# A change to a kernel

A Trainium2 kernel in Tile for eight cores. Each change is traced through the code before it is run; then its result is given, and at the end why.

## The inputs

From the reference program:

~~~python
kernel_name = 'mk_prb_d1_jaxref_r8_8ea115'
_drawn_inputs = setup_float32
def setup_float32(seed: int=0):
    np.random.seed(seed)
    _w = jnp.asarray
    def _L0_attn_setup():
        import jax, jax.numpy as jnp
        import numpy as np
        N_EMBD = 128
        N_HEAD = 16
        HEAD_DIM = N_EMBD // N_HEAD
        LATENT_DIM = N_EMBD // 2
        B, T = (4, 256)
        key = jax.random.key(0)
        ks = jax.random.split(key, 5)
        def init(k, fan_in, fan_out):
            bound = 1.0 / np.sqrt(fan_in)
            return jax.random.uniform(k, (fan_in, fan_out), jnp.float32, -bound, bound)
        return {'x': jax.random.normal(ks[0], (B, T, N_EMBD), jnp.float32), 'Wc_down': init(ks[1], N_EMBD, LATENT_DIM), 'Wq_up': init(ks[2], LATENT_DIM, N_EMBD), 'Wkv_up': init(ks[3], LATENT_DIM, 2 * HEAD_DIM), 'Wc_proj': init(ks[4], N_EMBD, N_EMBD)}
    _L0_attn_in = _L0_attn_setup()
    def _L0_ffn_setup():
        import jax, jax.numpy as jnp
        import numpy as np
        B, S, D, F, E, NS, K = (2, 128, 128, 512, 8, 8, 2)
        FS = F // NS
        key = jax.random.key(0)
        ks = jax.random.split(key, 8)
        scale = 0.02
        return {'hidden_states': jax.random.normal(ks[0], (B, S, D), jnp.float32), 'gate_W': jax.random.normal(ks[1], (E, D), jnp.float32) * scale, 'w1_e': jax.random.normal(ks[2], (E, D, F), jnp.float32) * scale, 'w3_e': jax.random.normal(ks[3], (E, D, F), jnp.float32) * scale, 'w2_e': jax.random.normal(ks[4], (E, F, D), jnp.float32) * scale, 'w1_s': jax.random.normal(ks[5], (NS, D, FS), jnp.float32) * scale, 'w3_s': jax.random.normal(ks[6], (NS, D, FS), jnp.float32) * scale, 'w2_s': jax.random.normal(ks[7], (NS, FS, D), jnp.float32) * scale}
    _L0_ffn_in = _L0_ffn_setup()
    _d = {'L0_attn_x': _L0_attn_in['x'], 'L0_attn_Wc_down': _L0_attn_in['Wc_down'], 'L0_attn_Wq_up': _L0_attn_in['Wq_up'], 'L0_attn_Wkv_up': _L0_attn_in['Wkv_up'], 'L0_attn_Wc_proj': _L0_attn_in['Wc_proj'], 'L0_ffn_gate_W': _L0_ffn_in['gate_W'], 'L0_ffn_w1_e': _L0_ffn_in['w1_e'], 'L0_ffn_w3_e': _L0_ffn_in['w3_e'], 'L0_ffn_w2_e': _L0_ffn_in['w2_e'], 'L0_ffn_w1_s': _L0_ffn_in['w1_s'], 'L0_ffn_w3_s': _L0_ffn_in['w3_s'], 'L0_ffn_w2_s': _L0_ffn_in['w2_s']}
    _x0 = _d['L0_attn_x']
    _d['L0_attn_x'] = jax.random.normal(jax.random.fold_in(jax.random.key(0), 1), (8, 512, 128), dtype=_x0.dtype)
    del _x0
    return _d
def setup_float32(seed=0):
    import zlib
    import numpy as np
    out = dict(_drawn_inputs(seed))
    spreads = {}
    factors = {'L0_attn_Wc_down': 2.803,
     'L0_attn_Wq_up': 8.0,
     'L0_attn_Wkv_up': 2.872,
     'L0_attn_Wc_proj': 2.883,
     'L0_ffn_gate_W': 8.0,
     'L0_ffn_w1_e': 8.0,
     'L0_ffn_w3_e': 8.0,
     'L0_ffn_w2_e': 8.0,
     'L0_ffn_w1_s': 8.0,
     'L0_ffn_w3_s': 8.0,
     'L0_ffn_w2_s': 8.0}
    for name, (base, spread) in spreads.items():
        noise = np.random.default_rng([zlib.crc32(name.encode()), seed]).standard_normal(out[name].shape)
        drawn = base * np.exp(spread * noise) if base else spread * noise
        out[name] = jnp.asarray(drawn.astype(out[name].dtype))
    for name, factor in factors.items():
        out[name] = (out[name] * factor).astype(out[name].dtype)
    return out
def setup_inputs():
    return {k: jnp.asarray(v).astype(jnp.bfloat16) for k, v in setup_float32(0).items()}
~~~

## The kernel

This version passes the check below.

~~~python
import numpy as np
import ml_dtypes
import concourse.bass as bass
import concourse.tile as tile
from concourse import mybir
F32 = mybir.dt.float32
BF = mybir.dt.bfloat16
ALU = mybir.AluOpType
ACTF = mybir.ActivationFunctionType
AX = mybir.AxisListType
CAP = 64
NS = 32
SHIFT = 55.0
SCALE = float(1.0 / np.sqrt(8.0))
def input_shard_spec():
    return {"L0_attn_x": (("core_a", "core_b", "hbm"), None, None)}
def _consts():
    p = np.arange(128)
    c = {}
    c["ident"] = np.eye(128)
    c["kmask"] = (p[:, None] // 8 == np.arange(16)[None, :]).astype(np.float64)
    s = np.arange(NS)
    c["cmask"] = np.where(s[None, :] > p[:, None], -1e30, 0.0)
    c["tri"] = (p[:, None] < p[None, :]).astype(np.float64)
    c["iota"] = np.tile(np.arange(1, CAP + 1), (128, 1))
    c["kone"] = np.tile(((p % 32 == 16) | (p % 32 == 17)).astype(np.float64)[None, :], (128, 1))
    names = list(c)
    offs, o = {}, 0
    for n in names:
        offs[n] = (o, c[n].shape[1])
        o += c[n].shape[1]
    b = np.concatenate([c[n] for n in names], axis=1).astype(ml_dtypes.bfloat16)
    f = np.zeros((128, 2), np.float32)
    f[:, 0] = np.where((p % 32 >= 8) & (p % 32 < 16), -1.0, 0.0)
    f[:, 1] = 1e-5
    return b, f, offs
def kernel(tc, ins, outs):
    nc = tc.nc
    x = ins["L0_attn_x"]
    wd, wq, wkv, wp = (ins["L0_attn_" + n] for n in ("Wc_down", "Wq_up", "Wkv_up", "Wc_proj"))
    gw = ins["L0_ffn_gate_W"]
    w1, w3, w2 = (ins["L0_ffn_" + n] for n in ("w1_e", "w3_e", "w2_e"))
    w1s, w3s, w2s = (ins["L0_ffn_" + n] for n in ("w1_s", "w3_s", "w2_s"))
    out = outs[0]
    cb, cf, offs = _consts()
    cb_d = nc.inline_tensor(cb, name="cb")
    cf_d = nc.inline_tensor(cf, name="cf")
    from contextlib import ExitStack
    es = ExitStack()
    with es:
        cp = es.enter_context(tc.sbuf_pool(name="cp", bufs=1))
        wk = es.enter_context(tc.sbuf_pool(name="wk", bufs=2))
        pp = es.enter_context(tc.sbuf_pool(name="pp", bufs=3))
        ps = es.enter_context(tc.psum_pool(name="ps", bufs=4))
        def m(shape=(128, 512), dt=F32):
            return ps.tile(list(shape), dt, tag="m", name="m")
        def big(shape):
            return ps.tile(list(shape), F32, tag="s2", name="s2", bufs=2)
        x_sb = cp.tile([128, 4, 128], BF, name="x_sb")
        nc.sync.dma_start(out=x_sb[:], in_=x[0].rearrange("(p i) d -> p i d", i=4))
        cbs = cp.tile([128, cb.shape[1]], BF, name="cbs")
        nc.sync.dma_start(out=cbs[:], in_=cb_d[:, :])
        wd_sb = cp.tile([128, 64], BF, name="wd_sb")
        nc.sync.dma_start(out=wd_sb[:], in_=wd[:, :])
        C = {n: cbs[:, o:o + w] for n, (o, w) in offs.items()}
        cfs = cp.tile([128, 2], F32, name="cfs")
        nc.sync.dma_start(out=cfs[:], in_=cf_d[:, :])
        wqkv = cp.tile([64, 144], BF, name="wqkv")
        nc.scalar.dma_start(out=wqkv[:, 0:128], in_=wq[:, :])
        nc.scalar.dma_start(out=wqkv[:, 128:144], in_=wkv[:, :])
        gw_sb = cp.tile([8, 128], BF, name="gw_sb")
        w1s_sb = cp.tile([128, 8, 64], BF, name="w1s_sb")
        w3s_sb = cp.tile([128, 8, 64], BF, name="w3s_sb")
        nc.sync.dma_start(out=w1s_sb[:], in_=w1s.rearrange("n d f -> d n f"))
        nc.sync.dma_start(out=w3s_sb[:], in_=w3s.rearrange("n d f -> d n f"))
        nc.sync.dma_start(out=gw_sb[:], in_=gw[:, :])
        w2s_sb = cp.tile([128, 4, 128], BF, name="w2s_sb")
        nc.sync.dma_start(out=w2s_sb[:], in_=w2s.rearrange("n f d -> (n f) d").rearrange("(p o) d -> p o d", o=4))
        wp_sb = cp.tile([128, 128], BF, name="wp_sb")
        nc.sync.dma_start(out=wp_sb[:], in_=wp[:, :])
        w1_sb = cp.tile([128, 8, 512], BF, name="w1_sb")
        w3_sb = cp.tile([128, 8, 512], BF, name="w3_sb")
        w2_sb = cp.tile([128, 8, 4, 128], BF, name="w2_sb")
        for q in range(4):
            e0, e1 = 2 * q, 2 * q + 2
            nc.sync.dma_start(out=w1_sb[:, e0:e1, :], in_=w1[e0:e1].rearrange("e d f -> d e f"))
            nc.sync.dma_start(out=w3_sb[:, e0:e1, :], in_=w3[e0:e1].rearrange("e d f -> d e f"))
        for q in range(4):
            e0, e1 = 2 * q, 2 * q + 2
            nc.sync.dma_start(out=w2_sb[:, e0:e1, :, :], in_=w2[e0:e1].rearrange("e (p o) d -> p e o d", o=4))
        eps = cp.tile([128, 1], F32, name="eps")
        nc.gpsimd.memset(eps[:], 1e-5)
        scr = cp.tile([128, 2], F32, name="scr")
        nc.vector.memset(scr[:], 1.0)
        nc.scalar.activation(out=scr[:, 0:1], in_=scr[:, 1:2], func=ACTF.Sqrt)
        dummy = cp.tile([128, 512], BF, name="dummy")
        nc.vector.memset(dummy[:], 0.0)
        ones = cp.tile([128, 128], BF, name="ones")
        nc.gpsimd.memset(ones[:], 1.0)
        one = cp.tile([1, 512], BF, name="one")
        nc.vector.memset(one[:], 1.0)
        warm = m()
        for _ in range(9):
            nc.tensor.matmul(warm[:], lhsT=dummy[:, 0:128], rhs=dummy[:], start=True, stop=True)
        negm = cp.tile([128, 4, 16, 32], BF, name="negm")
        nc.gpsimd.memset(negm[:], 0.0)
        nc.gpsimd.memset(negm[:, :, :, 17], -198.0)
        wqst = cp.tile([128, 2, 4, 4, 32], BF, name="wqst")
        nc.vector.memset(wqst[:], 0.0)
        wkst = cp.tile([128, 2, 4, 32], BF, name="wkst")
        nc.vector.memset(wkst[:], 0.0)
        kpad = cp.tile([128, 4, 512], BF, name="kpad")
        nc.gpsimd.memset(kpad[:], 0.0)
        va = cp.tile([128, 4, 9], BF, name="va")
        nc.gpsimd.memset(va[:], 1.0)
        st = cp.tile([128, 4, 6], F32, name="st")
        mv = cp.tile([128, 4, 2], F32, name="mv")
        for i in range(4):
            nc.vector.bn_stats(out=st[:, i, :], in_=x_sb[:, i, :])
        for i in range(4):
            nc.vector.bn_aggr(out=mv[:, i, :], in_=st[:, i, :])
        rstd = cp.tile([128, 4], F32, name="rstd")
        std = cp.tile([128, 4], F32, name="std")
        nc.scalar.activation(out=std[:], in_=mv[:, :, 1], func=ACTF.Sqrt, bias=eps[:], scale=1.0)
        nc.vector.reciprocal(rstd[:], std[:])
        def warmup(n, w=512):
            for _ in range(n):
                nc.tensor.matmul(warm[:, 0:w], lhsT=dummy[:, 0:128], rhs=dummy[:, 0:w], start=True, stop=True)
        wdT_ps = m((64, 128), BF)
        nc.tensor.transpose(wdT_ps[:], wd_sb[:], C["ident"])
        wdT = cp.tile([64, 128], BF, name="wdT")
        nc.scalar.copy(wdT[:], wdT_ps[:])
        warmup(4, 256)
        xnb = cp.tile([128, 4, 128], BF, name="xnb")
        xh = cp.tile([128, 512], BF, name="xh")
        xhp = xh[:].rearrange("c (p i) -> c i p", i=4)
        xts = []
        for ii in range(2):
            xt_ps = m((128, 2, 128), BF)
            xts.append(xt_ps)
            for i in (2 * ii, 2 * ii + 1):
                nc.vector.tensor_scalar(xnb[:, i, :], x_sb[:, i, :], mv[:, i, 0:1], rstd[:, i:i + 1], op0=ALU.subtract, op1=ALU.mult)
                nc.tensor.transpose(xt_ps[:, i % 2, :], xnb[:, i, :], C["ident"])
        warmup(2, 256)
        wf_ps = m((128, 144))
        nc.tensor.matmul(wf_ps[:], lhsT=wdT[:], rhs=wqkv[:], start=True, stop=True)
        wf = cp.tile([128, 2, 144], BF, name="wf")
        nc.scalar.copy(wf[:, 0, :], wf_ps[:])
        wkrep = cp.tile([128, 16, 8], BF, name="wkrep")
        nc.scalar.copy(wkrep[:], wf[:, 0, None, 128:136].to_broadcast([128, 16, 8]))
        for ii in range(2):
            nc.scalar.copy(xhp[:, 2 * ii:2 * ii + 2, :], xts[ii][:])
        q_ps = m()
        nc.tensor.matmul(q_ps[:], lhsT=wf[:, 0, 0:128], rhs=xh[:], start=True, stop=True)
        kr_ps = m((128, NS))
        nc.tensor.matmul(kr_ps[:], lhsT=wkrep[:].rearrange("l h d -> l (h d)"), rhs=xh[:, 0:NS], start=True, stop=True)
        qt = cp.tile([128, 512], BF, name="qt")
        nc.scalar.copy(qt[:], q_ps[:])
        kbd = cp.tile([128, 16, NS], BF, name="kbd")
        nc.vector.tensor_tensor(kbd[:], C["kmask"][:, :, None].to_broadcast([128, 16, NS]),
                                kr_ps[:, None, :].to_broadcast([128, 16, NS]), op=ALU.mult)
        qa = cp.tile([128, 4, 512], BF, name="qa")
        kk = cp.tile([128, 512], BF, name="kk")
        nc.vector.tensor_tensor(wf[:, 1, :], wf_ps[:], wf[:, 0, :], op=ALU.subtract)
        for z in range(2):
            for r in range(2):
                nc.vector.tensor_copy(wkst[:, z, :, 8 * r:8 * r + 8], wf[:, z, None, 128:136].to_broadcast([128, 4, 8]))
                nc.gpsimd.tensor_copy(wqst[:, z, :, :, 8 * r:8 * r + 8], wf[:, z, 0:128].rearrange("l (g j d) -> l g j d", g=4, j=4))
        warmup(3)
        def sample(g):
            sm = m((128, 4, 4, NS))
            for i in range(4):
                nc.tensor.matmul(sm[:, i, :, :], lhsT=qt[:, i * 128:(i + 1) * 128], rhs=kbd[:, 4 * g:4 * g + 4, :], start=True, stop=(i > 0))
                if i == 0:
                    nc.tensor.matmul(sm[:, 0, :, :], lhsT=C["ident"], rhs=C["cmask"][:, None, :].to_broadcast([128, 4, NS]), start=False, stop=True)
            nc.vector.tensor_reduce(out=negm[:, :, 4 * g:4 * g + 4, 16], in_=sm[:], axis=AX.X, op=ALU.max, negate=True)
        def stack(g):
            qg = m()
            for z in range(2):
                nc.tensor.matmul(qg[:], lhsT=wqst[:, z, g, :, :].rearrange("l j c -> l (j c)"), rhs=xh[:], start=(z == 0), stop=False)
            for i in range(4):
                nc.tensor.matmul(qg[:, i * 128:(i + 1) * 128], lhsT=negm[:, i, 4 * g:4 * g + 4, :].rearrange("p j c -> p (j c)"),
                                 rhs=C["ident"], start=False, stop=(i == 3))
            (nc.scalar.copy if g == 0 else nc.vector.tensor_copy)(qa[:, g, :], qg[:])
        sample(0)
        k_ps = big((128, 2, 512))[:, 0, :]
        for z in range(2):
            nc.tensor.matmul(k_ps, lhsT=wkst[:, z, :, :].rearrange("l j c -> l (j c)"), rhs=xh[:], start=(z == 0), stop=False)
        nc.tensor.matmul(k_ps, lhsT=C["kone"][0:1, :], rhs=one[:], start=False, stop=True)
        kh = cp.tile([128, 512], BF, name="kh")
        nc.scalar.copy(kh[:], k_ps)
        nc.scalar.activation(out=scr[:, 0:1], in_=kh[:, 0:1], func=ACTF.Exp)
        warmup(2)
        stack(0)
        nc.vector.scalar_tensor_tensor(kk[:], kh[:], cfs[:, 0:1], k_ps, op0=ALU.mult, op1=ALU.add)
        for j in range(4):
            r = slice(32 * j, 32 * j + 32)
            nc.vector.tensor_copy(kpad[r, j, :], kk[r, :])
        hs = cp.tile([128, 4, 512], BF, name="hs")
        w1f = w1s_sb[:].rearrange("d n f -> d (n f)").rearrange("d (p o) -> d p o", o=4)
        w3f = w3s_sb[:].rearrange("d n f -> d (n f)").rearrange("d (p o) -> d p o", o=4)
        def shared():
            for o in range(4):
                gp, up_ = m(), m()
                nc.tensor.matmul(gp[:], lhsT=w1f[:, :, o], rhs=xh[:], start=True, stop=True)
                nc.tensor.matmul(up_[:], lhsT=w3f[:, :, o], rhs=xh[:], start=True, stop=True)
                th = wk.tile([128, 512], BF, tag="sg", name="sg")
                nc.scalar.activation(out=th[:], in_=gp[:], func=ACTF.Tanh, scale=0.5)
                t = wk.tile([128, 512], BF, tag="st", name="st")
                nc.vector.scalar_tensor_tensor(t[:], th[:], 1.0, gp[:], op0=ALU.add, op1=ALU.mult)
                nc.vector.scalar_tensor_tensor(hs[:, o, :], t[:], 0.03125, up_[:], op0=ALU.mult, op1=ALU.mult)
                yield
        yt = cp.tile([128, 4, 128], BF, name="yt")
        rla = cp.tile([128, 4, 4, 4], F32, name="rla")
        probs = {}
        def scores(g):
            pa, pb = [], []
            probs[g] = (pa, pb, [])
            def score(dst, j, b, t0):
                n = dst.shape[-1]
                nc.tensor.matmul(dst, lhsT=kpad[:, j, b * 128:(b + 1) * 128], rhs=qa[:, g, t0:t0 + n], start=True, stop=True)
            for jp in range(2):
                for kind in range(2):
                    s2 = big((128, 2, 512))
                    for jj in range(2):
                        j = 2 * jp + jj
                        if kind == 0:
                            score(s2[:, jj, :], j, 0, 0)
                        else:
                            score(s2[:, jj, 0:384], j, 1, 128)
                            score(s2[:, jj, 384:512], j, 3, 384)
                    p = pp.tile([128, 2, 512], BF, tag="pa%d" % kind, name="p", bufs=6)
                    nc.scalar.activation(out=p[:], in_=s2[:], func=ACTF.Exp, scale=SCALE)
                    for a in ((0,) if kind == 0 else (0, 384)):
                        nc.gpsimd.affine_select(out=p[:, :, a:a + 128], in_=p[:, :, a:a + 128], compare_op=ALU.is_ge, fill=0.0, base=0,
                                                pattern=[[0, 2], [1, 128]], channel_multiplier=-1)
                    (pa if kind == 0 else pb).append(p)
                    yield
            s2 = big((128, 4, 256))
            for j in range(4):
                score(s2[:, j, :], j, 2, 256)
            pc = pp.tile([128, 4, 256], BF, tag="pc", name="pc", bufs=3)
            nc.scalar.activation(out=pc[:], in_=s2[:], func=ACTF.Exp, scale=SCALE)
            nc.gpsimd.affine_select(out=pc[:, :, 0:128], in_=pc[:, :, 0:128], compare_op=ALU.is_ge, fill=0.0, base=0,
                                    pattern=[[0, 4], [1, 128]], channel_multiplier=-1)
            probs[g][2].append(pc)
            yield
        def attend(g):
            pa, pb, pcs = probs.pop(g)
            y = m((128, 4, 4, 9))
            for j in range(4):
                A, B = pa[j // 2][:, j % 2, :], pb[j // 2][:, j % 2, :]
                for i in range(4):
                    for b in range(i + 1):
                        if b == 0:
                            w = A[:, i * 128:(i + 1) * 128]
                        elif b == 1:
                            w = B[:, (i - 1) * 128:i * 128]
                        elif b == 2:
                            w = pcs[0][:, j, (i - 2) * 128:(i - 1) * 128]
                        else:
                            w = B[:, 384:512]
                        nc.tensor.matmul(y[:, i, j, :], lhsT=w, rhs=va[:, b, :], start=(b == 0), stop=(b == i))
                yield
            rl = rla[:, g, :, :]
            nc.vector.reciprocal(rl, y[:, :, :, 8])
            flg = fl[:, 16 * g:16 * g + 16].rearrange("p (i j) -> p i j", i=4)
            nc.vector.tensor_scalar(flg, rl, 1e34, None, op0=ALU.is_gt)
            nc.vector.scalar_tensor_tensor(flg, rl, 1e-36, flg, op0=ALU.is_lt, op1=ALU.add)
            if g == 3:
                warmup(3)
                nc.tensor.matmul(f_ps, lhsT=ones[:, 0:1], rhs=fl[:], start=True, stop=True)
                nc.vector.tensor_reduce(out=fli[:], in_=f_ps, axis=AX.X, op=ALU.max)
            nc.vector.tensor_tensor(yt[:, :, 32 * g:32 * g + 32].rearrange("p i (j d) -> p i j d", j=4), y[:, :, :, 0:8],
                                    rla[:, g, :, :, None].to_broadcast([128, 4, 4, 8]), op=ALU.mult)
        h = cp.tile([128, 8, 2, 4, 128], BF, name="h")
        obs = cp.tile([128, 4, 4, 128], BF, name="obs")
        w1v = w1_sb[:].rearrange("d e (p o) -> d e p o", o=4)
        w3v = w3_sb[:].rearrange("d e (p o) -> d e p o", o=4)
        fl = cp.tile([128, 96], BF, name="fl")
        fli = cp.tile([1, 1], mybir.dt.int32, name="fli")
        def up(es, hf, silu, tags="m"):
            for n, e in enumerate(es):
                rhs = xg[:, e, 2 * hf:2 * hf + 2, :].rearrange("p i c -> p (i c)")
                if tags[n % len(tags)] == "s":
                    gu = big((128, 2, 4, 128))
                    gu = (gu[:, 0, :, :], gu[:, 1, :, :])
                else:
                    gu = (m((128, 4, 128))[:], m((128, 4, 128))[:])
                for k, w in enumerate((w1v, w3v)):
                    for o in range(4):
                        nc.tensor.matmul(gu[k][:, o, :], lhsT=w[:, e, :, o], rhs=rhs, start=True, stop=True)
                sg = wk.tile([128, 4, 128], BF, tag="sg", name="sg")
                hd = h[:, e, hf, :, :]
                if silu:
                    nc.scalar.activation(out=sg[:], in_=gu[0], func=ACTF.Silu)
                    nc.vector.scalar_tensor_tensor(hd, sg[:], 2.0, gu[1], op0=ALU.mult, op1=ALU.mult)
                else:
                    nc.scalar.activation(out=sg[:], in_=gu[0], func=ACTF.Tanh, scale=0.5)
                    t = wk.tile([128, 4, 128], BF, tag="st", name="st")
                    nc.vector.scalar_tensor_tensor(t[:], sg[:], 1.0, gu[0], op0=ALU.add, op1=ALU.mult)
                    nc.vector.tensor_tensor(hd, t[:], gu[1], op=ALU.mult)
                yield
        def down(hf, qq):
            o_ps = m((128, 2, 2, 128))
            for q in range(2):
                for i in range(2):
                    for o in range(4):
                        for z in range(2):
                            e = 4 * qq + 2 * q + z
                            nc.tensor.matmul(o_ps[64 * z:64 * z + 64, q, i, :], lhsT=h[:, e, hf, o, 64 * i:64 * i + 64], rhs=w2_sb[:, e, o, :], start=(o == 0), stop=(o == 3))
            q0, i0 = 2 * qq, 2 * hf
            nc.vector.tensor_tensor(obs[:, q0:q0 + 2, i0:i0 + 2, :], o_ps[:], gsl[:, q0:q0 + 2, i0:i0 + 2, None].to_broadcast([128, 2, 2, 128]), op=ALU.mult)
        def mix(*its):
            its = list(its)
            while its:
                its = [it for it in its if next(it, "end") != "end"]
        from itertools import chain
        gates = cp.tile([128, 4, 8], BF, name="gates")
        disp = cp.tile([128, 4, 8, CAP], BF, name="disp")
        xg = cp.tile([128, 8, 4, CAP], BF, name="xg")
        cmb = cp.tile([128, 4, 4, 128], BF, name="cmb")
        pos = cp.tile([128, 4, 8], BF, name="pos")
        def route():
            xrT_ps = m((128, 512), BF)
            for i in range(4):
                nc.tensor.transpose(xrT_ps[:, i * 128:(i + 1) * 128], x_sb[:, i, :], C["ident"])
            xrT = cp.tile([128, 512], BF, name="xrT")
            nc.vector.tensor_copy(xrT[:], xrT_ps[:])
            gt_ps = m((128, 8), BF)
            nc.tensor.transpose(gt_ps[:], gw_sb[:], C["ident"][0:8, 0:8])
            gwt = cp.tile([128, 8], BF, name="gwt")
            nc.vector.tensor_copy(gwt[:], gt_ps[:])
            lg_ps = m((128, 5, 8))
            for i in range(4):
                nc.tensor.matmul(lg_ps[:, i, :], lhsT=xrT[:, i * 128:(i + 1) * 128], rhs=gwt[:], start=True, stop=True)
            nc.tensor.matmul(lg_ps[:, 4, :], lhsT=ones[:], rhs=gwt[:], start=True, stop=True)
            gs = cp.tile([128, 4, 8], F32, name="gs")
            nc.vector.tensor_tensor(gs[:], mv[:, :, 0:1].to_broadcast([128, 4, 8]), lg_ps[:, None, 4, :].to_broadcast([128, 4, 8]), op=ALU.mult)
            lg = cp.tile([128, 4, 8], F32, name="lg")
            nc.vector.tensor_tensor(lg[:], lg_ps[:, 0:4, :], gs[:], op=ALU.subtract)
            nc.vector.tensor_tensor(lg[:], lg[:], rstd[:, :, None].to_broadcast([128, 4, 8]), op=ALU.mult)
            top = cp.tile([128, 4, 8], F32, name="top")
            for i in range(4):
                nc.vector.max(out=top[:, i, :], in_=lg[:, i, :])
            sel = cp.tile([128, 4, 8], BF, name="sel")
            nc.vector.tensor_tensor(sel[:], lg[:], top[:, :, 1:2].to_broadcast([128, 4, 8]), op=ALU.is_ge)
            pos_ps = m((128, 4, 8))
            nc.tensor.matmul(pos_ps[:].rearrange("p i e -> p (i e)"), lhsT=C["tri"], rhs=sel[:].rearrange("p i e -> p (i e)"), start=True, stop=True)
            nc.vector.scalar_tensor_tensor(pos[:], pos_ps[:], 1.0, sel[:], op0=ALU.add, op1=ALU.mult)
            ex = cp.tile([128, 4, 8], F32, name="ex")
            nc.vector.tensor_tensor(ex[:], lg[:], top[:, :, 0:1].to_broadcast([128, 4, 8]), op=ALU.subtract)
            nc.scalar.activation(out=ex[:], in_=ex[:], func=ACTF.Exp)
            sume = cp.tile([128, 4], F32, name="sume")
            nc.vector.tensor_reduce(out=sume[:], in_=ex[:], axis=AX.X, op=ALU.add)
            nc.vector.reciprocal(sume[:], sume[:])
            nc.vector.scalar_tensor_tensor(ex[:], ex[:], 0.25, sel[:], op0=ALU.mult, op1=ALU.mult)
            nc.vector.tensor_tensor(gates[:], ex[:], sume[:, :, None].to_broadcast([128, 4, 8]), op=ALU.mult)
        def values():
            v_ps = m((128, 4, 8))
            for i in range(4):
                for z in range(2):
                    nc.tensor.matmul(v_ps[:, i, :], lhsT=xh[:, i * 128:(i + 1) * 128], rhs=wf[:, z, 136:144], start=(z == 0), stop=(z == 1))
            nc.vector.tensor_copy(va[:, :, 0:8], v_ps[:])
        def gather(i):
            nc.vector.tensor_tensor(disp[:, i, :, :], C["iota"][:, None, :].to_broadcast([128, 8, CAP]),
                                    pos[:, i, :, None].to_broadcast([128, 8, CAP]), op=ALU.is_equal)
            xg_ps = m()
            nc.tensor.matmul(xg_ps[:], lhsT=xnb[:, i, :], rhs=disp[:, i, :, :].rearrange("p e c -> p (e c)"), start=True, stop=True)
            nc.vector.tensor_copy(xg[:, :, i, :], xg_ps[:].rearrange("p (e c) -> p e c", e=8))
        gsl = cp.tile([128, 4, 4], F32, name="gsl")
        def slots():
            gs_ps = m((128, 4, 4, 2))
            for i in range(4):
                ct = m((128, 4, 128), BF)
                for q in range(4):
                    d = disp[:, i, 2 * q:2 * q + 2, :].rearrange("p e c -> p (e c)")
                    nc.tensor.transpose(ct[:, q, :], d, C["ident"])
                    nc.tensor.matmul(gs_ps[:, q, i, :], lhsT=d, rhs=gates[:, i, 2 * q:2 * q + 2], start=True, stop=True)
                nc.vector.tensor_copy(cmb[:, i, :, :], ct[:])
                yield
            for z in range(2):
                nc.vector.tensor_copy(gsl[64 * z:64 * z + 64, :, :], gs_ps[64 * z:64 * z + 64, :, :, z])
        s0, s1 = scores(0), scores(1)
        next(s0)
        next(s0)
        route()
        next(s0)
        next(s0)
        sample(1)
        stack(1)
        next(s0)
        next(s1)
        sample(2)
        stack(2)
        next(s1)
        values()
        next(s1)
        sample(3)
        stack(3)
        next(s1)
        gather(0)
        next(s1)
        gather(1)
        nc.vector.tensor_scalar(fl[:, 64:96], pos[:].rearrange("p i e -> p (i e)"), CAP + 0.5, None, op0=ALU.is_gt)
        def gathers():
            for i in (2, 3):
                gather(i)
                yield
        mix(scores(2), shared(), chain(attend(0), gathers()))
        mix(scores(3), up(range(0, 4), 0, False), chain(attend(1), slots()))
        late = tc.manual_schedule(engines={mybir.EngineType.PE, mybir.EngineType.Activation, mybir.EngineType.DVE})
        es.enter_context(late)
        f_ps = big((1, 2, 512))[:, 0, 0:96]
        mid = up(range(4, 8), 0, False, "mms")
        mix(attend(2))
        next(mid)
        mix(attend(3))
        mix(mid)
        down(0, 0)
        bad = nc.values_load(fli[0:1, 0:1], min_val=0, max_val=256)
        with tc.If(bad > 0, preferred_fallthrough_block=False):
            cm = cp.tile([128, 896], BF, name="cm")
            nc.gpsimd.memset(cm[:], 0.0)
            nc.gpsimd.affine_select(out=cm[:], in_=cm[:], compare_op=ALU.is_ge, fill=-1e30, base=384, pattern=[[-1, 896]], channel_multiplier=1)
            kt_ps = m((8, 512))
            for z in range(2):
                nc.tensor.matmul(kt_ps[:], lhsT=wf[:, z, 128:136], rhs=xh[:], start=(z == 0), stop=(z == 1))
            kt = cp.tile([8, 2, 512], BF, name="kt")
            nc.vector.tensor_copy(kt[:, 0, :], kt_ps[:])
            nc.vector.tensor_tensor(kt[:, 1, :], kt_ps[:], kt[:, 0, :], op=ALU.subtract)
            with tc.For_i(0, 16, 1) as hh:
                with tc.For_i(0, 4, 1) as ii:
                    qh_ps = m((8, 128))
                    for z in range(2):
                        nc.tensor.matmul(qh_ps[:], lhsT=wf[:, z, bass.ds(hh * 8, 8)], rhs=xh[:, bass.ds(ii * 128, 128)], start=(z == 0), stop=(z == 1))
                    qh = wk.tile([8, 2, 128], BF, tag="qh", name="qh")
                    nc.vector.tensor_copy(qh[:, 0, :], qh_ps[:])
                    nc.vector.tensor_tensor(qh[:, 1, :], qh_ps[:], qh[:, 0, :], op=ALU.subtract)
                    sc = m()
                    for n, (zq, zk) in enumerate(((0, 0), (0, 1), (1, 0))):
                        nc.tensor.matmul(sc[:], lhsT=qh[:, zq, :], rhs=kt[:, zk, :], start=(n == 0), stop=False)
                    nc.tensor.matmul(sc[:], lhsT=C["ident"], rhs=cm[:, bass.ds(384 - ii * 128, 512)], start=False, stop=True)
                    mx = wk.tile([128, 2], F32, tag="mx", name="mx")
                    nc.vector.tensor_reduce(out=mx[:, 0:1], in_=sc[:], axis=AX.X, op=ALU.max)
                    nc.vector.tensor_scalar(mx[:, 1:2], mx[:, 0:1], -SCALE, None, op0=ALU.mult)
                    pr_ = wk.tile([128, 512], BF, tag="pr", name="pr")
                    nc.scalar.activation(out=pr_[:], in_=sc[:], func=ACTF.Exp, scale=SCALE, bias=mx[:, 1:2])
                    pt_ps = m((128, 512), BF)
                    for b in range(4):
                        nc.tensor.transpose(pt_ps[:, b * 128:(b + 1) * 128], pr_[:, b * 128:(b + 1) * 128], C["ident"])
                    pt = wk.tile([128, 512], BF, tag="pt", name="pt")
                    nc.vector.tensor_copy(pt[:], pt_ps[:])
                    ys = m((128, 9))
                    for b in range(4):
                        nc.tensor.matmul(ys[:], lhsT=pt[:, b * 128:(b + 1) * 128], rhs=va[:, b, :], start=(b == 0), stop=(b == 3))
                    nc.vector.reciprocal(mx[:, 0:1], ys[:, 8:9])
                    nc.vector.tensor_tensor(yt[:, bass.ds(ii, 1), bass.ds(hh * 8, 8)].rearrange("p x d -> p (x d)"), ys[:, 0:8], mx[:, 0:1].to_broadcast([128, 8]), op=ALU.mult)
            rt = cp.tile([128, 4, 128], F32, name="rt")
            nc.vector.memset(rt[:], 0.0)
            with tc.For_i(0, 8, 1) as ee:
                hx = wk.tile([128, 4, 512], BF, tag="hx", name="hx", bufs=1)
                with tc.For_i(0, 4, 1) as oo:
                    gx, ux = m(), m()
                    nc.tensor.matmul(gx[:], lhsT=w1v[:, bass.ds(ee, 1), :, bass.ds(oo, 1)].rearrange("d x p y -> d (x p y)"), rhs=xh[:], start=True, stop=True)
                    nc.tensor.matmul(ux[:], lhsT=w3v[:, bass.ds(ee, 1), :, bass.ds(oo, 1)].rearrange("d x p y -> d (x p y)"), rhs=xh[:], start=True, stop=True)
                    sx = wk.tile([128, 512], BF, tag="sg", name="sg")
                    nc.scalar.activation(out=sx[:], in_=gx[:], func=ACTF.Silu)
                    nc.vector.scalar_tensor_tensor(hx[:, bass.ds(oo, 1), :].rearrange("f x t -> f (x t)"), sx[:], 2.0, ux[:], op0=ALU.mult, op1=ALU.mult)
                hxv = hx[:].rearrange("f o (p i) -> f o p i", i=4)
                with tc.For_i(0, 4, 1) as ii:
                    ox = m((128, 1, 128))
                    for o in range(4):
                        nc.tensor.matmul(ox[:, 0, :], lhsT=hxv[:, o, :, bass.ds(ii, 1)].rearrange("f p x -> f (p x)"), rhs=w2_sb[:, bass.ds(ee, 1), o, :].rearrange("f x d -> f (x d)"), start=(o == 0), stop=(o == 3))
                    tx = wk.tile([128, 1, 128], F32, tag="tx", name="tx", bufs=1)
                    nc.vector.tensor_tensor(tx[:], ox[:], gates[:, bass.ds(ii, 1), bass.ds(ee, 1)].to_broadcast([128, 1, 128]), op=ALU.mult)
                    nc.vector.tensor_tensor(rt[:, bass.ds(ii, 1), :], rt[:, bass.ds(ii, 1), :], tx[:], op=ALU.add)
            nc.vector.tensor_tensor(x_sb[:], x_sb[:], rt[:], op=ALU.add)
            nc.vector.memset(cmb[:], 0.0)
        yT = cp.tile([128, 512], BF, name="yT")
        def turn():
            yT_ps = m((128, 512), BF)
            for i in range(4):
                nc.tensor.transpose(yT_ps[:, i * 128:(i + 1) * 128], yt[:, i, :], C["ident"])
            nc.vector.tensor_copy(yT[:], yT_ps[:])
        yTv = yT[:].rearrange("c (p i) -> c p i", i=4)
        hsv = hs[:].rearrange("f o (p i) -> f o p i", i=4)
        mine = [cp.tile([128, 2, 128], BF, name="mine%d" % z) for z in range(2)]
        every = [cp.tile([128, 8, 256], BF, name="every%d" % z) for z in range(2)]
        outv = out.rearrange("r (p i) d -> p r i d", i=4)
        fins = {}
        def base(z):
            fin = fins[z] = m((128, 2, 128))
            for i in (2 * z, 2 * z + 1):
                f = fin[:, i % 2, :]
                nc.tensor.matmul(f, lhsT=C["ident"], rhs=x_sb[:, i, :], start=(i % 2 == 0), stop=False)
                for o in range(4):
                    nc.tensor.matmul(f, lhsT=hsv[:, o, :, i], rhs=w2s_sb[:, o, :], start=False, stop=False)
                nc.tensor.matmul(f, lhsT=yTv[:, :, i], rhs=wp_sb[:], start=False, stop=False)
        def combine(z, qs):
            for q in qs:
                for i in (2 * z, 2 * z + 1):
                    nc.tensor.matmul(fins[z][:, i % 2, :], lhsT=cmb[:, i, q, :], rhs=obs[:, q, i, :], start=False, stop=(i % 2 == 1 and q == 3))
        def send(z):
            nc.scalar.copy(mine[z][:], fins[z][:])
            cc.remote_dma_broadcast_einops(every[z][:], mine[z][:].rearrange("p i d -> p (i d)"), remote_sem=cc.sems[z], repeat="R p f -> S p R f")
        with tc.collective(replica_groups=[list(range(8))], shared_outs=[e[:] for e in every], sems=2) as cc:
            later = up(range(0, 8), 1, True, "ssm")
            next(later)
            down(0, 1)
            turn()
            next(later)
            next(later)
            base(0)
            combine(0, range(4))
            send(0)
            next(later)
            next(later)
            down(1, 0)
            next(later)
            next(later)
            base(1)
            combine(1, (0, 1))
            next(later)
            down(1, 1)
            combine(1, (2, 3))
            send(1)
            for z in range(2):
                cc.wait_inc(cc.sems[z], 16, acquire=[every[z][:]])
        for z in range(2):
            nc.sync.dma_start(out=outv[:, :, 2 * z:2 * z + 2, :], in_=every[z][:].rearrange("p r (i d) -> p r i d", i=2))
~~~

## The check

Each version is built for the chip and then run in the instruction-level simulator with its race detector on. The run must end, and the outputs must be finite and agree with the reference within bounds. A version can fail by a data race, a semaphore race, a deadlock, NaN or inf, wrong values, a read of memory that it has not written, or a refusal by the build. The simulator fills memory that was never written with NaN and refuses most reads of bytes that still belong to an earlier tile. Tile gives a tile its slot at its first write; tiles of one tag take their slots in the order in which the code first writes them, while other ready work may be reordered; a deadlock over slots is found when the kernel is built. The race detector takes semaphore waits and drains, with what follows from them, as order. Queue order serves between TensorE's matmuls and transposes, except in the row-tile case below; on another engine it does not order a compute instruction's write after an earlier compute instruction's read, whatever the distance. It also counts as data races, when nothing orders them, two engines on one PSUM bank and 32-partition quadrant, reads included; two matmuls from different row tiles of one tiling mode into one bank and quadrant; and two Pool instructions in which different Q7 cores both read or both write the same 16 partitions, the cores being counted from each operand's start partition. A wait on an engine's compute instruction covers its earlier compute instructions. Most reads of SBUF or PSUM bytes last written under another tensor's name are refused, padding included.

## Change 1, to the kernel above

~~~diff
--- before.py
+++ after.py
@@ -204,7 +204,7 @@
                 gp, up_ = m(), m()
                 nc.tensor.matmul(gp[:], lhsT=w1f[:, :, o], rhs=xh[:], start=True, stop=True)
                 nc.tensor.matmul(up_[:], lhsT=w3f[:, :, o], rhs=xh[:], start=True, stop=True)
-                th = wk.tile([128, 512], BF, tag="sg", name="sg")
+                th = wk.tile([128, 512], BF, tag="sg", name="sg", bufs=3)
                 nc.scalar.activation(out=th[:], in_=gp[:], func=ACTF.Tanh, scale=0.5)
                 t = wk.tile([128, 512], BF, tag="st", name="st")
                 nc.vector.scalar_tensor_tensor(t[:], th[:], 1.0, gp[:], op0=ALU.add, op1=ALU.mult)
@@ -262,15 +262,13 @@
                             w = B[:, 384:512]
                         nc.tensor.matmul(y[:, i, j, :], lhsT=w, rhs=va[:, b, :], start=(b == 0), stop=(b == i))
                 yield
+            yield
             rl = rla[:, g, :, :]
             nc.vector.reciprocal(rl, y[:, :, :, 8])
             flg = fl[:, 16 * g:16 * g + 16].rearrange("p (i j) -> p i j", i=4)
             nc.vector.tensor_scalar(flg, rl, 1e34, None, op0=ALU.is_gt)
             nc.vector.scalar_tensor_tensor(flg, rl, 1e-36, flg, op0=ALU.is_lt, op1=ALU.add)
-            if g == 3:
-                warmup(3)
-                nc.tensor.matmul(f_ps, lhsT=ones[:, 0:1], rhs=fl[:], start=True, stop=True)
-                nc.vector.tensor_reduce(out=fli[:], in_=f_ps, axis=AX.X, op=ALU.max)
+            yield
             nc.vector.tensor_tensor(yt[:, :, 32 * g:32 * g + 32].rearrange("p i (j d) -> p i j d", j=4), y[:, :, :, 0:8],
                                     rla[:, g, :, :, None].to_broadcast([128, 4, 4, 8]), op=ALU.mult)
         h = cp.tile([128, 8, 2, 4, 128], BF, name="h")
@@ -279,27 +277,31 @@
         w3v = w3_sb[:].rearrange("d e (p o) -> d e p o", o=4)
         fl = cp.tile([128, 96], BF, name="fl")
         fli = cp.tile([1, 1], mybir.dt.int32, name="fli")
+        def unit(e, hf, silu, tag="m"):
+            rhs = xg[:, e, 2 * hf:2 * hf + 2, :].rearrange("p i c -> p (i c)")
+            if tag == "s":
+                gu = big((128, 2, 4, 128))
+                gu = (gu[:, 0, :, :], gu[:, 1, :, :])
+            else:
+                gu = (m((128, 4, 128))[:], m((128, 4, 128))[:])
+            for k, w in enumerate((w1v, w3v)):
+                for o in range(4):
+                    nc.tensor.matmul(gu[k][:, o, :], lhsT=w[:, e, :, o], rhs=rhs, start=True, stop=True)
+            sg = wk.tile([128, 4, 128], BF, tag="sg", name="sg", bufs=3)
+            hd = h[:, e, hf, :, :]
+            nc.scalar.activation(out=sg[:], in_=gu[0], func=ACTF.Silu if silu else ACTF.Tanh, scale=1.0 if silu else 0.5)
+            yield
+            if silu:
+                nc.vector.scalar_tensor_tensor(hd, sg[:], 2.0, gu[1], op0=ALU.mult, op1=ALU.mult)
+            else:
+                t = wk.tile([128, 4, 128], BF, tag="st", name="st")
+                nc.vector.scalar_tensor_tensor(t[:], sg[:], 1.0, gu[0], op0=ALU.add, op1=ALU.mult)
+                yield
+                nc.vector.tensor_tensor(hd, t[:], gu[1], op=ALU.mult)
         def up(es, hf, silu, tags="m"):
             for n, e in enumerate(es):
-                rhs = xg[:, e, 2 * hf:2 * hf + 2, :].rearrange("p i c -> p (i c)")
-                if tags[n % len(tags)] == "s":
-                    gu = big((128, 2, 4, 128))
-                    gu = (gu[:, 0, :, :], gu[:, 1, :, :])
-                else:
-                    gu = (m((128, 4, 128))[:], m((128, 4, 128))[:])
-                for k, w in enumerate((w1v, w3v)):
-                    for o in range(4):
-                        nc.tensor.matmul(gu[k][:, o, :], lhsT=w[:, e, :, o], rhs=rhs, start=True, stop=True)
-                sg = wk.tile([128, 4, 128], BF, tag="sg", name="sg")
-                hd = h[:, e, hf, :, :]
-                if silu:
-                    nc.scalar.activation(out=sg[:], in_=gu[0], func=ACTF.Silu)
-                    nc.vector.scalar_tensor_tensor(hd, sg[:], 2.0, gu[1], op0=ALU.mult, op1=ALU.mult)
-                else:
-                    nc.scalar.activation(out=sg[:], in_=gu[0], func=ACTF.Tanh, scale=0.5)
-                    t = wk.tile([128, 4, 128], BF, tag="st", name="st")
-                    nc.vector.scalar_tensor_tensor(t[:], sg[:], 1.0, gu[0], op0=ALU.add, op1=ALU.mult)
-                    nc.vector.tensor_tensor(hd, t[:], gu[1], op=ALU.mult)
+                for _ in unit(e, hf, silu, tags[n % len(tags)]):
+                    pass
                 yield
         def down(hf, qq):
             o_ps = m((128, 2, 2, 128))
@@ -408,16 +410,28 @@
                 gather(i)
                 yield
         mix(scores(2), shared(), chain(attend(0), gathers()))
-        mix(scores(3), up(range(0, 4), 0, False), chain(attend(1), slots()))
-        late = tc.manual_schedule(engines={mybir.EngineType.PE, mybir.EngineType.Activation, mybir.EngineType.DVE})
-        es.enter_context(late)
+        mix(scores(3), up(range(0, 2), 0, False), chain(attend(1), slots()))
+        mix(attend(2))
+        es.enter_context(tc.manual_schedule(engines={mybir.EngineType.PE, mybir.EngineType.Activation, mybir.EngineType.DVE}))
+        def end(it):
+            for _ in it:
+                pass
+        ua = unit(2, 0, False, "m")
+        next(ua)
+        at = attend(3)
+        next(at)
+        next(ua)
+        ub = unit(3, 0, False, "s")
+        next(ub)
+        next(at)
+        end(ua)
+        warmup(4)
         f_ps = big((1, 2, 512))[:, 0, 0:96]
-        mid = up(range(4, 8), 0, False, "mms")
-        mix(attend(2))
-        next(mid)
-        mix(attend(3))
-        mix(mid)
-        down(0, 0)
+        nc.tensor.matmul(f_ps, lhsT=ones[:, 0:1], rhs=fl[:], start=True, stop=True)
+        nc.vector.tensor_reduce(out=fli[:], in_=f_ps, axis=AX.X, op=ALU.max)
+        end(at)
+        end(ub)
+        end(unit(4, 0, False, "m"))
         bad = nc.values_load(fli[0:1, 0:1], min_val=0, max_val=256)
         with tc.If(bad > 0, preferred_fallthrough_block=False):
             cm = cp.tile([128, 896], BF, name="cm")
@@ -464,7 +478,7 @@
                     gx, ux = m(), m()
                     nc.tensor.matmul(gx[:], lhsT=w1v[:, bass.ds(ee, 1), :, bass.ds(oo, 1)].rearrange("d x p y -> d (x p y)"), rhs=xh[:], start=True, stop=True)
                     nc.tensor.matmul(ux[:], lhsT=w3v[:, bass.ds(ee, 1), :, bass.ds(oo, 1)].rearrange("d x p y -> d (x p y)"), rhs=xh[:], start=True, stop=True)
-                    sx = wk.tile([128, 512], BF, tag="sg", name="sg")
+                    sx = wk.tile([128, 512], BF, tag="sg", name="sg", bufs=3)
                     nc.scalar.activation(out=sx[:], in_=gx[:], func=ACTF.Silu)
                     nc.vector.scalar_tensor_tensor(hx[:, bass.ds(oo, 1), :].rearrange("f x t -> f (x t)"), sx[:], 2.0, ux[:], op0=ALU.mult, op1=ALU.mult)
                 hxv = hx[:].rearrange("f o (p i) -> f o p i", i=4)
@@ -505,23 +519,26 @@
             nc.scalar.copy(mine[z][:], fins[z][:])
             cc.remote_dma_broadcast_einops(every[z][:], mine[z][:].rearrange("p i d -> p (i d)"), remote_sem=cc.sems[z], repeat="R p f -> S p R f")
         with tc.collective(replica_groups=[list(range(8))], shared_outs=[e[:] for e in every], sems=2) as cc:
-            later = up(range(0, 8), 1, True, "ssm")
-            next(later)
+            end(unit(5, 0, True, "s"))
+            end(unit(6, 0, True, "s"))
+            turn()
+            down(0, 0)
+            end(unit(7, 0, True, "m"))
+            end(unit(0, 1, True, "s"))
+            end(unit(1, 1, True, "s"))
+            base(0)
             down(0, 1)
-            turn()
-            next(later)
-            next(later)
-            base(0)
+            end(unit(2, 1, True, "s"))
+            end(unit(3, 1, True, "m"))
             combine(0, range(4))
             send(0)
-            next(later)
-            next(later)
+            end(unit(4, 1, True, "s"))
+            end(unit(5, 1, True, "s"))
             down(1, 0)
-            next(later)
-            next(later)
+            end(unit(6, 1, True, "s"))
+            end(unit(7, 1, True, "s"))
             base(1)
             combine(1, (0, 1))
-            next(later)
             down(1, 1)
             combine(1, (2, 3))
             send(1)
~~~

### Trace

1. Hunks in order.
 - `shared()`: tag `sg` gets `bufs=3`.
 - `attend`: one `yield` is added after the j loop and one after the flag operations. The `g == 3` block (warmup, `f_ps` matmul, reduce into `fli`) goes.
 - `unit` is new: the body of `up` with yields inside. It uses tags `m` or `s2`, `sg` (3) and `st`; `up` now runs it to its end.
 - The main sequence changes: `up(range(0, 2))`, `attend(2)` before the manual schedule, then hand-stepped `ua`, `at`, `ub`, then warmup, the `f_ps` matmul, the reduce into `fli`, `end(at)`, `end(ub)` and unit 4.
 - `sx` in the fallback: `bufs=3`.
 - The collective section: units 5 to 7 of half 0 and units 0 to 7 of half 1, with `turn`, `down`, `base`, `combine` and `send` moved.

2. Tag `sg`. Its users are `th`, `sg` in `unit` and `sx`, and all three now say `bufs=3`. One extra [128, 512] bf16 slot is 1024 bytes per partition, which is small growth. No user of the tag is left at the old count.

3. PSUM slots before the manual schedule. Tag `m` has 4 one-bank slots and `s2` has 2 two-bank slots, 8 banks in all. `warm` is an `m` tile and keeps its slot until its last write, now `warmup(4)`. Does a longer-lived `y` starve the others?
 - In `mix(scores(2), shared(), chain(attend(0), gathers()))`, one round needs `warm`, `y`, `gp` and `up_`: 4 slots.
 - `shared` has four trips, in rounds 1 to 4. `attend(0)` writes j = 0 to 3 in the same rounds, reaches the new yield in round 5, the flags in round 6 and `yt` in round 7. `gather(2)` first needs a slot after `y` has had its last reader.
 - In the next mix, `up(range(0, 2))` uses two pairs in rounds 1 and 2 beside `y` and `warm`. `slots()` begins after `attend(1)` is done, with `gs_ps`, `ct` and `warm`.
 No round needs a fifth live slot.

4. Slots in the manual part.
 - `attend(2)` ends in code before it, so its `y` has all its DVE readers queued. `ua` takes two `m` slots and `y` of `attend(3)` the one left by the earlier `y`, beside `warm`: 4.
 - `ub` takes one `s2` and `f_ps` the other. The `pc` score tile of `scores(3)` was read by its Exp earlier.
 - Unit 4 takes two `m` slots after `end(ua)` queued the last reads of its pair and `warmup(4)` the last write of `warm`.
 No slot cycle appears: each needed release comes from work earlier in the written order.

5. Hand-stepping `attend(3)`. The generator yields once per j (4 times), once after the loop, and once after the flag operations. The code calls `next(at)` as follows.
 - First call: the j = 0 matmuls, then it stops at yield 1.
 - Second call, after `next(ub)`: the j = 1 matmuls, then it stops at yield 2.
 - No third call occurs before `nc.tensor.matmul(f_ps, lhsT=ones[:, 0:1], rhs=fl[:], start=True, stop=True)`.
 - `end(at)` comes after the reduce into `fli`. It runs j = 2, j = 3, the fifth stop, the reciprocal and flags, the sixth stop, then the `yt` multiply.
 So when the `f_ps` matmul is written, the flag lines of g = 3 have not been.

6. Who writes `fl` before that matmul? `fl` is [128, 96] bf16, in a pool with `bufs=1`, and no memset touches it.
 - `flg = fl[:, 16 * g:16 * g + 16]` gives columns 0:16, 16:32, 32:48 and 48:64 for g = 0, 1, 2, 3.
 - `fl[:, 64:96]` is written by the `tensor_scalar` with `CAP + 0.5`.
 - `attend(0)`, `attend(1)` and `attend(2)` have been run to their ends by `mix`, so 0:48 and 64:96 are written.
 - Columns 48:64 are written only by the two flag operations of `attend(3)`, which appear after the matmul.
 The matmul's `rhs=fl[:]` takes all 96 columns, 48:64 included.

7. Could scheduling put the flags first? Dependencies are recorded as the instructions are traced, so a later write to 48:64 is a write after the matmul's read and must wait for it. The DVE and PE are also under the manual schedule here. DVE order is reduce into `fli`, then the `attend(3)` reciprocal and flags; PE order is the `f_ps` matmul, then j = 2 and j = 3. In the version before the change, the matmul sat inside `attend` after the `is_lt` flag line, so the columns were filled. Here nothing fills them, on any schedule.

8. What the read meets. `fl` is a single allocation with other columns already written, so its slot exists and the build has no allocation reason to object. The 16 columns hold bytes never written, 32 bytes per partition. The simulator's fill there is NaN. The matmul would give NaN in `f_ps` columns 48:64, which the reduce into `fli` reads, and `values_load` would choose the branch on `fli`. The first event is the matmul's read of unwritten memory.

9. Remaining places.
 - `ua` splits at `tanh`, `t` and `hd`. `st` has 2 slots and the two `t` tiles live in turn.
 - `ub` waits across `end(at)` holding an `s2` slot, while unit 4 uses `m`.
 - `scale=1.0` for Silu is the former default, and the tanh form gives (tanh(g/2) + 1)·g·u, which is 2·silu(g)·u, the same as the Silu form.
 - `down(0, 0)` needs `h` of experts 0 to 3, half 0: from `up` 0 and 1, `ua`, `ub`. `down(0, 1)` needs 4 to 7: all done by then. `down(1, 0)` follows half-1 units 0 to 3, `down(1, 1)` units 4 to 7.
 - `base(0)` follows `turn()`, and `combine(0, range(4))` follows `down(0, 1)`.
 - `fins[0]` holds an `m` slot while `o_ps` and unit (3, 1) come and go: at most four.
 These close.

10. Weighing. The slot questions of steps 3 and 4 close, so the build should go through. The read of `fl[:, 48:64]` is certain on every schedule and comes before the branch load and the outputs. NaN follows from it, but the unwritten read is the earlier event. The forecast is a failure by a read of memory that was never written.

Verdict before the run: it reads memory that it has not written, or goes out of bounds (chance of passing: 3 in 100).

### Result

The version read memory that it had not written, or went out of bounds.

~~~text
concourse.bass_interp.WorkerFailure: Worker process crashed during simulation: 1 (exit code 1), 2 (exit code 1), 3 (exit code 1), 4 (exit code 1), 5 (exit code 1), 6 (exit code 1), 7 (exit code 1), 8 (exit code 1)
Worker 1 raised RuntimeError: Attempt to read data for sbuf tensor fl_274 (id: 48) accessed memory that's partially uninitialized
(The other workers' errors are in this exception's `raised`, and on stderr.)
~~~

## Trying a fix

Step 6 found it: `fl_274` in the message is `fl`, [128, 96], partially uninitialized because columns 48:64 await `attend(3)`. Step 5 counts two `next(at)` calls before the `f_ps` matmul. The flags need six, so four more belong at the second call.

~~~diff
--- before.py
+++ after.py
@@ -424,5 +424,6 @@
         ub = unit(3, 0, False, "s")
         next(ub)
-        next(at)
+        for _ in range(5):
+            next(at)
         end(ua)
         warmup(4)
~~~

Six calls in all carry `attend(3)` through j = 3 and both flag operations, so all 96 columns are written before the matmul. The `yt` multiply stays in `end(at)`. The peak remains four `m` slots: `warm`, the pair of `ua` and `y`; `ub` and `f_ps` take the two `s2` slots. DVE now does the flags before the last product of `ua`, which closes no cycle. The remaining risk is a race or another fault in the rearranged collective section. Chance of passing: 88 in 100.

The patched version passed the check.

The pass confirms that the flags of `attend(3)` now precede the `f_ps` matmul, and that the rearranged sections bring no further failure; it was not run on a chip. The patch cures the fault. It gives up writing j = 2 and j = 3 after that matmul, which the flags require, and puts the flags ahead of the last product of `ua`, which they do not: the added calls could also stand between `end(ua)` and `warmup(4)`.

## Why change 1 failed

A consumer moved out of a generator sees only what the `next` calls written before it have run; the recorded order makes any later write wait for its read. The rule comes from how dependencies are traced, in written order. In the first kernel the matmul stood inside `attend`, after the `is_lt` line, so no count of stops could separate them.

On a chip the matmul would also read whatever those columns held, and `fli`, which selects the fallback branch, would ignore head group 3 and depend on stale bytes. That follows from the code; not run on a chip.

The trace in hindsight. The forecast was right, by the real cause. Steps 5 and 6 decided it, and step 7 closed the escape through scheduling; all three hold.

The rounds that step 3 gives for `attend(0)` hold on recount: the fourth call stops at the in-loop yield for j = 3, the fifth at the new yield, the sixth after the flags, and the seventh runs the `yt` multiply.

The failing version reached simulation, and a deadlock over slots is found when the kernel is built, so its build bears out the conclusion of steps 3, 4 and 9 that the slots close. That run stops at the `fl` read, so it settles nothing of what step 9 says about values. The patched version keeps those lines and passed, which supports that part.

To carry over. When a generator gains yields and is stepped by hand, count its stops against the `next` calls placed before each consumer moved out of it, and check that every column the consumer reads has been written by then.
